# A change to a kernel

A Trainium2 kernel in Tile for eight cores. Each change is traced through the code before it is run; then its result is given, and at the end why.

## The inputs

From the reference program:

~~~python
kernel_name = 'mk_adj_preln_d1_adj_r2_580e47'
_drawn_inputs = setup_float32
def setup_float32(seed: int=0):
    np.random.seed(seed)
    _w = jnp.asarray
    def _rec_inputs():
        import jax
        import jax.numpy as jnp
        _gk = jax.random.key(0)
        x = -9.806e-05 + 1 * jax.random.normal(jax.random.fold_in(_gk, 1), (2048, 128), jnp.float32)
        _a = jax.random.bernoulli(jax.random.fold_in(_gk, 2), 0.0078125, (2048, 2048))
        _a = jnp.logical_or(_a, jnp.eye(2048, dtype=bool))
        _af = _a.astype(jnp.float32)
        _af = _af * jax.random.uniform(jax.random.fold_in(_gk, 3), (2048, 2048), jnp.float32, 0.05, 1)
        adj = _af
        return (x, adj)
    x, adj = _rec_inputs()
    def _L0_gnn_setup():
        import jax, jax.numpy as jnp
        import numpy as np
        N_NODE = 2048
        N_FEA_IN = 128
        N_FEA_OUT = 128
        key = jax.random.key(0)
        k_x, k_a, k_w, k_att = jax.random.split(key, 4)
        stdv_w = 1.0 / np.sqrt(N_FEA_OUT)
        stdv_a = 1.0 / np.sqrt(2 * N_FEA_OUT)
        X = jax.random.normal(k_x, (N_NODE, N_FEA_IN), dtype=jnp.float32)
        A = jax.random.uniform(k_a, (N_NODE, N_NODE), dtype=jnp.float32)
        W = jax.random.uniform(k_w, (N_FEA_IN, N_FEA_OUT), minval=-stdv_w, maxval=stdv_w, dtype=jnp.float32)
        a = jax.random.uniform(k_att, (1, 2 * N_FEA_OUT), minval=-stdv_a, maxval=stdv_a, dtype=jnp.float32)
        return {'X': X, 'A': A, 'W': W, 'a': a}
    _L0_gnn_all = _L0_gnn_setup()
    _L0_gnn_in = {k: v for k, v in _L0_gnn_all.items() if k in ('W', 'a')}
    del _L0_gnn_all
    return {'x': x, 'adj': adj, 'L0_gnn_W': _L0_gnn_in['W'], 'L0_gnn_a': _L0_gnn_in['a']}
def setup_float32(seed=0):
    import zlib
    import numpy as np
    out = dict(_drawn_inputs(seed))
    spreads = {}
    factors = {}
    for name, (base, spread) in spreads.items():
        noise = np.random.default_rng([zlib.crc32(name.encode()), seed]).standard_normal(out[name].shape)
        drawn = base * np.exp(spread * noise) if base else spread * noise
        out[name] = jnp.asarray(drawn.astype(out[name].dtype))
    for name, factor in factors.items():
        out[name] = (out[name] * factor).astype(out[name].dtype)
    return out
def setup_inputs():
    return {k: jnp.asarray(v).astype(jnp.bfloat16) for k, v in setup_float32(0).items()}
~~~

## The kernel

This version passes the check below.

~~~python
import concourse.bass as bass
from concourse import mybir
from concourse.libnrt import PhysicalAddress, get_dma_mask_from_physical, logical_to_physical_core_id
from concourse.masks import make_identity
A = mybir.AluOpType
AF = mybir.ActivationFunctionType
BF = mybir.dt.bfloat16
F32 = mybir.dt.float32
GROUPS = [list(range(8))]
CORES = ("core_a", "core_b", "hbm")
def input_shard_spec():
    return {"x": (CORES, None), "adj": (CORES, None)}
def kernel(tc, ins, outs):
    nc = tc.nc
    x, adj, W, a = ins["x"], ins["adj"], ins["L0_gnn_W"], ins["L0_gnn_a"]
    out = outs[0]
    NT = 16
    with (
        tc.sbuf_pool(name="sb", bufs=1) as p,
        tc.sbuf_pool(name="wk", bufs=3) as wk,
        tc.tile_pool(name="ps", bufs=1, space=bass.MemoryType.PSUM) as pp,
        tc.manual_schedule(),
    ):
        nc.scalar.preload_act_table_set("natural_log_exp_and_others")
        xs = p.tile([128, 2, 128], BF, name="xs")
        nc.sync.dma_start(out=xs[:].rearrange("p k f -> p (k f)"), in_=x.rearrange("(p k) f -> p (k f)", k=2))
        wt = p.tile([128, 128], BF, name="wt")
        nc.sync.dma_start(out=wt[:], in_=W[:, :])
        ar = p.tile([1, 256], BF, name="ar")
        nc.gpsimd.dma_start(out=ar[:], in_=a[:, :])
        adjv = adj.rearrange("(p k) i -> p k i", k=2)
        an = []
        for c in range(4):
            anc = p.tile([128, 2, 512], BF, name="an%d" % c)
            halves = [anc[:, k, :] for k in range(2)]
            if c == 0:
                halves = [p.tile([128, 512], BF, name="an0_%d" % k)[:] for k in range(2)]
                for k in range(2):
                    nc.sync.dma_start(out=halves[k], in_=adjv[:, k, 0:512])
            elif c < 3:
                nc.sync.dma_start(out=anc[:], in_=adjv[:, :, c * 512 : (c + 1) * 512])
            an.append([h.rearrange("p (r q m) -> p r q m", q=128, m=2) for h in halves])
        warm = p.tile([128, 128], BF, name="warm")
        nc.vector.memset(warm[:], 0.0)
        def pieces(r):
            if r == 3:
                return [slice(0, 256)]
            if r < 4:
                return [slice(0, 128), slice(128, 256)]
            return [slice(c, c + 64) for c in (0, 128, 64, 192)]
        slots = [range(0, 1), range(1, 3), range(3, 6), range(6, 8)]
        O = [p.tile([128, len(rs), 256], BF, name="O%d" % i) for i, rs in enumerate(slots)]
        for o in O:
            nc.vector.memset(o[:], 0.0)
        ident = p.tile([128, 128], BF, name="ident")
        make_identity(nc, ident[:])
        epst = p.tile([128, 1], F32, name="epst")
        nc.gpsimd.memset(epst[:], 1e-5)
        one1 = p.tile([1, 1], BF, name="one1")
        nc.gpsimd.memset(one1[:], 1.0)
        sall = p.tile([128, NT, 2], F32, name="sall")
        XW = p.tile([128, NT, 128], BF, name="XW")
        B0 = p.tile([128, 8, 128], BF, name="B0")
        B1 = [p.tile([128, 8, 64], BF, name="B1_%d" % h) for h in range(2)]
        with tc.collective(
            replica_groups=GROUPS, shared_outs=[sall[:], XW[:], B0[:], B1[0][:], B1[1][:], *(o[:] for o in O)], sems=8
        ) as cc:
            def bcast(k, dst, src):
                inc = cc.remote_dma_broadcast_einops(dst, src, remote_sem=cc.sems[k], repeat="R p f -> S p R f")
                cc.wait_inc(cc.sems[k], inc, acquire=[dst])
            psd = pp.tile([128, 128], F32, name="psd", tag="b")
            def spin(n, psd):
                for _ in range(n):
                    nc.tensor.matmul(psd[:], warm[:], warm[:], start=True, stop=True)
            AT = p.tile([128, NT, 256], BF, name="AT")
            psAs = {}
            def tpose(c, qs, ks=(0, 1)):
                if c not in psAs:
                    psAs[c] = pp.tile([128, 4, 256], BF, name="psA", tag=["t3", "m1", "b1", "m0"][c])
                for q in qs:
                    for k in ks:
                        nc.tensor.transpose(
                            psAs[c][:, q, k * 128 : (k + 1) * 128], an[c][k][:, q // 2, :, q % 2], ident[:]
                        )
            def tevac(c, copy):
                copy(out=AT[:, c * 4 : c * 4 + 4, :], in_=psAs[c][:])
            st = p.tile([128, 2, 6], F32, name="st")
            mv = p.tile([128, 2, 2], F32, name="mv")
            hb = [p.tile([128, 128], BF, name="hb%d" % t) for t in range(2)]
            hT = [p.tile([128, 128], BF, name="hT%d" % t) for t in range(2)]
            wT = p.tile([128, 128], BF, name="wT")
            acol = p.tile([128, 2], BF, name="acol")
            wa = p.tile([128, 2], BF, name="wa")
            rstd = p.tile([128, 2], F32, name="rstd")
            lnv = p.tile([128, 2], F32, name="lnv")
            so = p.tile([128, 2, 2], F32, name="so")
            for t in range(2):
                nc.vector.bn_stats(out=st[:, t, :], in_=xs[:, t, :])
            for t in range(2):
                nc.vector.bn_aggr(out=mv[:, t, :], in_=st[:, t, :])
            for t in range(2):
                nc.vector.tensor_scalar(
                    out=hb[t][:], in0=xs[:, t, :], scalar1=mv[:, t, 0:1], scalar2=0.0, op0=A.subtract, op1=A.max
                )
            spin(20, psd)
            psw = pp.tile([128, 128], BF, name="psw", tag="m0")
            nc.tensor.transpose(psw[:], wt[:], ident[:])
            nc.scalar.copy(out=wT[:], in_=psw[:])
            pst = [pp.tile([128, 128], BF, name="pst%d" % t, tag=["t0", "t2"][t]) for t in range(2)]
            psa = pp.tile([128, 4], F32, name="psa", tag="m1")
            for h in range(2):
                nc.tensor.matmul(psa[:, h : h + 1], ar[0:1, h * 128 : (h + 1) * 128], one1[:], start=True, stop=True)
            nc.scalar.copy(out=acol[:], in_=psa[:, 0:2])
            nc.scalar.activation(out=lnv[:], in_=mv[:, :, 1], func=AF.Ln, bias=epst[:])
            nc.scalar.activation(out=rstd[:], in_=lnv[:], func=AF.Exp, scale=-0.5)
            spin(2, psd)
            for t in range(2):
                nc.tensor.transpose(pst[t][:], hb[t][:], ident[:])
                nc.vector.tensor_copy(out=hT[t][:], in_=pst[t][:])
            psa2 = pp.tile([128, 4], F32, name="psa2", tag="b1")
            nc.tensor.matmul(psa2[:, 0:2], wT[:], acol[:], start=True, stop=True)
            nc.scalar.copy(out=wa[:], in_=psa2[:, 0:2])
            tpose(0, range(4), [0])
            psS = pp.tile([128, 2, 2], F32, name="psS", tag="t1")
            for t in range(2):
                nc.tensor.matmul(psS[:, t, :], hT[t][:], wa[:], start=True, stop=True)
            nc.vector.tensor_tensor(
                out=so[:], in0=psS[:], in1=rstd[:].unsqueeze(2).to_broadcast([128, 2, 2]), op=A.mult
            )
            bcast(0, sall[:].rearrange("p (r k) h -> p r (k h)", k=2), so[:].rearrange("p k h -> p (k h)"))
            nc.vector.memset(anc[0:1, 0, 0:1], 0.0)
            nc.sync.dma_start(out=anc[:], in_=adjv[:, :, 1536:])
            Po = p.tile([128, 2], BF, name="Po")
            nc.scalar.activation(out=Po[:], in_=so[:, :, 1], func=AF.Exp, scale=0.99)
            E2o = p.tile([128, 2], F32, name="E2o")
            nc.scalar.activation(out=E2o[:], in_=so[:, :, 1], func=AF.Exp, scale=0.01)
            tpose(0, range(4), [1])
            tevac(0, nc.vector.tensor_copy)
            psx = pp.tile([128, 2, 128], F32, name="psx", tag="t2")
            for t in range(2):
                nc.tensor.matmul(psx[:, t, :], hT[t][:], wt[:], start=True, stop=True)
            xwo = p.tile([128, 2, 128], BF, name="xwo")
            nc.vector.tensor_tensor(
                out=xwo[:], in0=psx[:], in1=rstd[:].unsqueeze(2).to_broadcast([128, 2, 128]), op=A.mult
            )
            tpose(1, range(4))
            tevac(1, nc.vector.tensor_copy)
            tpose(2, [0])
            Qb = p.tile([128, NT], BF, name="Qb")
            Qc = p.tile([128, NT], F32, name="Qc")
            Pe = p.tile([128, NT], F32, name="Pe")
            E2 = p.tile([128, NT], F32, name="E2")
            nc.scalar.activation(out=Qb[:], in_=sall[:, :, 0], func=AF.Exp, scale=0.99)
            nc.scalar.activation(out=Pe[:], in_=sall[:, :, 1], func=AF.Exp)
            nc.scalar.activation(out=E2[:], in_=sall[:, :, 1], func=AF.Exp, scale=0.01)
            nc.scalar.activation(out=Qc[:], in_=sall[:, :, 0], func=AF.Exp, scale=0.99)
            Qbc = p.tile([128, 2048], BF, name="Qbc")
            for c in range(4):
                psq = pp.tile([128, 512], F32, name="psq", tag=["t0", "t1", "t2", "b"][c])
                for q in range(4):
                    t = c * 4 + q
                    nc.tensor.matmul(
                        psq[:, q * 128 : (q + 1) * 128], Qb[:, t : t + 1].to_broadcast([128, 128]), ident[:],
                        start=True, stop=True,
                    )
                w = 256 if c == 0 else 512
                for o in range(0, 512, w):
                    nc.scalar.copy(out=Qbc[:, c * 512 + o : c * 512 + o + w], in_=psq[:, o : o + w])
            tpose(2, [1, 2, 3])
            Pbc = p.tile([128, 256], BF, name="Pbc")
            def pbc():
                psp = pp.tile([128, 256], F32, name="psp", tag="m1")
                for k in range(2):
                    nc.tensor.matmul(
                        psp[:, k * 128 : (k + 1) * 128], Po[:, k : k + 1].to_broadcast([128, 128]), ident[:],
                        start=True, stop=True,
                    )
                nc.scalar.copy(out=Pbc[:], in_=psp[:])
            G = p.tile([128, NT, 2048], BF, name="G")
            GT = p.tile([128, 2, NT, 128], BF, name="GT")
            order = [(0, 0, 2), (1, 0, 2), (0, 2, 4), (1, 2, 4), (0, 4, 8), (1, 4, 8), (2, 0, 8)]
            order += [(0, 8, 16), (1, 8, 16), (2, 8, 16)] + [(u, 0, 16) for u in range(3, NT)]
            for u, lo, hi in order:
                nc.vector.tensor_scalar(
                    out=G[:, u, lo * 128 : hi * 128], in0=Qbc[:, lo * 128 : hi * 128], scalar1=Pe[:, u : u + 1],
                    scalar2=E2[:, u : u + 1], op0=A.mult, op1=A.max,
                )
            psH = {}
            def mains(k, tiles, bank, lo=0, hi=128):
                w = hi - lo
                psm = pp.tile([128, 512], F32, name="psm", tag=bank)
                for u in range(NT):
                    for j, t in enumerate(tiles):
                        nc.tensor.matmul(
                            psm[:, j * w : (j + 1) * w], G[:, u, t * 128 : (t + 1) * 128],
                            AT[:, u, k * 128 + lo : k * 128 + hi],
                            start=u == 0 and j == 0, stop=u == NT - 1, skip_group_check=True,
                        )
                return psm
            class Unit:
                def __init__(self, psm, n, gt, att=None):
                    self.psm, self.n, self.gt = psm[:, :n], n, gt
                    tiles = [wk.tile([128, 512], F32, name=nm) for nm in ("ab", "rc", "sg")]
                    self.ab, self.rc, self.sg = (t[:, :n] for t in tiles)
                    self.att = wk.tile([128, 512], BF, name="att", bufs=4)[:, :n] if att is None else att
                def abs(self):
                    nc.scalar.activation(out=self.ab, in_=self.psm, func=AF.Abs)
                def ln(self):
                    nc.scalar.activation(out=self.rc, in_=self.ab, func=AF.Ln)
                def exp(self):
                    nc.scalar.activation(out=self.rc, in_=self.rc, func=AF.Exp, scale=-2.0)
                def mul(self):
                    nc.vector.tensor_tensor(out=self.sg, in0=self.psm, in1=self.gt, op=A.mult)
                def out(self):
                    nc.vector.scalar_tensor_tensor(
                        out=self.att, in0=self.rc, scalar=3e38, in1=self.sg, op0=A.min, op1=A.mult
                    )
            def gts(k, tiles):
                return GT[:, k, tiles[0] : tiles[-1] + 1, :].rearrange("p a b -> p (a b)")
            def evac(k, tiles, psm):
                un = Unit(psm, len(tiles) * 128, gts(k, tiles))
                for step in (un.abs, un.ln, un.exp, un.mul, un.out):
                    step()
                return un.att
            def bmm(tiles, att, psB):
                for j, t in enumerate(tiles):
                    nc.tensor.matmul(
                        psB[:], att[:, j * 128 : (j + 1) * 128], XW[:, t, :], start=t == 0, stop=t == NT - 1,
                    )
            def hmm(kk, Bh, h, part):
                for k, r in part:
                    if (k, h) not in psH:
                        psH[k, h] = pp.tile([128, 64], F32, name="psH", tag=["t2", "t3", "b", "t1"][2 * k + h])
                    nc.tensor.matmul(
                        psH[k, h][:], AT[:, 2 * r + kk, k * 128 : (k + 1) * 128], Bh(r),
                        start=kk == 0 and r == 0, stop=kk == 1 and r == 7, skip_group_check=True,
                    )
            def hmm0(part):
                for kr in part:
                    for h in range(2):
                        hmm(0, lambda r: B0[:, r, h * 64 : (h + 1) * 64], h, [kr])
            krs = [(k, r) for k in range(2) for r in range(8)]
            def bout(k, psB, lo, hi, sem, Ball):
                Bs = p.tile([128, hi - lo], BF, name="Bs%d" % sem)
                nc.vector.tensor_scalar(
                    out=Bs[:], in0=psB[:, lo:hi], scalar1=E2o[:, k : k + 1], scalar2=None, op0=A.mult
                )
                bcast(sem, Ball[:], Bs[:])
            g0 = [list(range(c * 4, c * 4 + 4)) for c in range(4)]
            g1 = g0[:3] + [[12, 13], [14], [15]]
            ps0 = [pp.tile([128, 512], F32, name="ps0_%d" % c, tag="t%d" % c) for c in range(4)]
            for n, (u, lo, hi) in enumerate(order):
                for t in range(lo, hi):
                    nc.tensor.matmul(
                        ps0[t // 4][:, (t % 4) * 128 : (t % 4 + 1) * 128], G[:, u, t * 128 : (t + 1) * 128],
                        AT[:, u, 0:128], start=u == 0 and t % 4 == 0, stop=u == NT - 1, skip_group_check=True,
                    )
                if n == 1:
                    pbc()
                    tevac(2, nc.scalar.copy)
                if 2 <= n < 6:
                    tpose(3, [n - 2])
                if n == 5:
                    tevac(3, nc.scalar.copy)
            bcast(1, XW[:].rearrange("p (r k) f -> p r (k f)", k=2), xwo[:].rearrange("p k f -> p (k f)"))
            for k in range(2):
                for t in range(NT):
                    nc.gpsimd.tensor_scalar(
                        out=GT[:, k, t, :], in0=Pbc[:, k * 128 : (k + 1) * 128], scalar1=Qc[:, t : t + 1],
                        scalar2=1.0, op0=A.mult, op1=A.max,
                    )
            psB0 = pp.tile([128, 128], F32, name="psB0", tag="b1")
            at0 = [evac(0, g0[c], ps0[c]) for c in range(4)]
            m = [mains(1, g1[0], "m0")]
            bmm(g0[0], at0[0], psB0)
            bmm(g0[1], at0[1], psB0)
            m.append(mains(1, g1[1], "m1"))
            bmm(g0[2], at0[2], psB0)
            bmm(g0[3], at0[3], psB0)
            bout(0, psB0, 0, 128, 2, B0)
            psB1 = pp.tile([128, 128], F32, name="psB1", tag="b1")
            at1 = [evac(1, g1[0], m[0])]
            m.append(mains(1, g1[2], "t0"))
            bmm(g1[0], at1[0], psB1)
            at1.append(evac(1, g1[1], m[1]))
            m.append(mains(1, g1[3], "t1"))
            at1.append(evac(1, g1[2], m[2]))
            bmm(g1[1], at1[1], psB1)
            m.append(mains(1, g1[4], "m0"))
            at1.append(evac(1, g1[3], m[3]))
            ma = mains(1, [15], "m1", 0, 64)
            mb = mains(1, [15], "t0", 64, 128)
            att15 = wk.tile([128, 512], BF, name="att", bufs=4)
            un = Unit(m[4], 128, gts(1, [14]))
            ua = Unit(ma, 64, GT[:, 1, 15, 0:64], att15[:, 0:64])
            ub = Unit(mb, 64, GT[:, 1, 15, 64:128], att15[:, 64:128])
            for step in (
                un.abs, un.ln, ua.abs, un.exp, ua.ln, ub.abs, ua.exp, ub.ln, ub.exp,
                un.mul, ua.mul, un.out, ub.mul, ua.out, ub.out,
            ):
                step()
            bmm(g1[2], at1[2], psB1)
            bmm(g1[3], at1[3], psB1)
            hmm0(krs[:4])
            bmm(g1[4], un.att, psB1)
            hmm0(krs[4:13])
            bmm(g1[5], att15, psB1)
            hmm0(krs[13:])
            for h in range(2):
                bout(1, psB1, h * 64, h * 64 + 64, 3 + h, B1[h])
            spin(20, pp.tile([128, 128], F32, name="psd2", tag="m0"))
            own = O[0][:, 0, :].rearrange("p (k f) -> p k f", k=2)
            for h in range(2):
                hmm(1, lambda r: B1[h][:, r, :], h, krs)
                for k in range(2):
                    fs = slice(h * 64, h * 64 + 64)
                    nc.vector.tensor_tensor(out=own[:, k, fs], in0=psH[k, h][:], in1=xs[:, k, fs], op=A.add)
            for arm in tc.SwitchCoreId([mybir.EngineType.Pool]):
                rank = arm.logical % 8
                base = arm.logical - rank
                phys = [logical_to_physical_core_id(base + r, arm.node_id_4) for r in range(8)]
                masks = [get_dma_mask_from_physical(phys[r], phys[0]) for r in range(8)]
                if rank:
                    dst = PhysicalAddress.from_phys(phys[0])
                    g = next(i for i, rs in enumerate(slots) if rank in rs)
                    for cols in pieces(rank):
                        cc.remote_dma(
                            O[g][:, rank - slots[g][0], cols], O[0][:, 0, cols], remote_sem=cc.sems[4 + g],
                            pid=dst.pnc, routing_id=dst.rid, dma_engine_mask=masks[rank],
                        )
                else:
                    for g, rs in list(enumerate(slots))[1:]:
                        inc = sum(bin(masks[r]).count("1") * len(pieces(r)) for r in rs)
                        cc.wait_inc(cc.sems[4 + g], inc, acquire=[O[g][:]])
            outv = out.rearrange("(r p k) f -> p r (k f)", p=128, k=2)
            for g, rs in enumerate(slots):
                nc.sync.dma_start(out=outv[:, rs[0] : rs[-1] + 1, :], in_=O[g][:])
~~~

## The check

Each version is built for the chip and then run in the instruction-level simulator with its race detector on. The run must end, and the outputs must be finite and agree with the reference within bounds. A version can fail by a data race, a semaphore race, a deadlock, NaN or inf, wrong values, a read of memory that it has not written, or a refusal by the build. The simulator fills memory that was never written with NaN and refuses most reads of bytes that still belong to an earlier tile. Tile gives a tile its slot at its first write; tiles of one tag take their slots in the order in which the code first writes them, while other ready work may be reordered; a deadlock over slots is found when the kernel is built.

## Change 1, to the kernel above

~~~diff
--- before.py
+++ after.py
@@ -163,9 +163,7 @@
                         psq[:, q * 128 : (q + 1) * 128], Qb[:, t : t + 1].to_broadcast([128, 128]), ident[:],
                         start=True, stop=True,
                     )
-                w = 256 if c == 0 else 512
-                for o in range(0, 512, w):
-                    nc.scalar.copy(out=Qbc[:, c * 512 + o : c * 512 + o + w], in_=psq[:, o : o + w])
+                nc.scalar.copy(out=Qbc[:, c * 512 : (c + 1) * 512], in_=psq[:])
             tpose(2, [1, 2, 3])
             Pbc = p.tile([128, 256], BF, name="Pbc")
             def pbc():
@@ -178,8 +176,8 @@
                 nc.scalar.copy(out=Pbc[:], in_=psp[:])
             G = p.tile([128, NT, 2048], BF, name="G")
             GT = p.tile([128, 2, NT, 128], BF, name="GT")
-            order = [(0, 0, 2), (1, 0, 2), (0, 2, 4), (1, 2, 4), (0, 4, 8), (1, 4, 8), (2, 0, 8)]
-            order += [(0, 8, 16), (1, 8, 16), (2, 8, 16)] + [(u, 0, 16) for u in range(3, NT)]
+            order = [(0, 0, 4), (1, 0, 4), (2, 0, 8), (3, 0, 8), (0, 4, 16), (1, 4, 16), (2, 8, 16), (3, 8, 16)]
+            order += [(u, 0, 16) for u in range(4, NT)]
             for u, lo, hi in order:
                 nc.vector.tensor_scalar(
                     out=G[:, u, lo * 128 : hi * 128], in0=Qbc[:, lo * 128 : hi * 128], scalar1=Pe[:, u : u + 1],
@@ -249,18 +247,20 @@
             g0 = [list(range(c * 4, c * 4 + 4)) for c in range(4)]
             g1 = g0[:3] + [[12, 13], [14], [15]]
             ps0 = [pp.tile([128, 512], F32, name="ps0_%d" % c, tag="t%d" % c) for c in range(4)]
+            begun = set()
             for n, (u, lo, hi) in enumerate(order):
                 for t in range(lo, hi):
                     nc.tensor.matmul(
                         ps0[t // 4][:, (t % 4) * 128 : (t % 4 + 1) * 128], G[:, u, t * 128 : (t + 1) * 128],
-                        AT[:, u, 0:128], start=u == 0 and t % 4 == 0, stop=u == NT - 1, skip_group_check=True,
-                    )
-                if n == 1:
+                        AT[:, u, 0:128], start=t // 4 not in begun, stop=u == NT - 1, skip_group_check=True,
+                    )
+                    begun.add(t // 4)
+                if n == 0:
                     pbc()
                     tevac(2, nc.scalar.copy)
-                if 2 <= n < 6:
-                    tpose(3, [n - 2])
-                if n == 5:
+                if n in (1, 3):
+                    tpose(3, [n - 1, n])
+                if n == 3:
                     tevac(3, nc.scalar.copy)
             bcast(1, XW[:].rearrange("p (r k) f -> p r (k f)", k=2), xwo[:].rearrange("p k f -> p (k f)"))
             for k in range(2):
~~~

### Trace

1. The hunks, in order.
 - Hunk 1: the evacuation of `psq` for c = 0 (tag `t0`) becomes one 512-column scalar copy instead of two of 256. c = 1..3 (tags `t1`, `t2`, `b`) keep 512 columns. Names `w` and `o` disappear from this scope.
 - Hunk 2: `order` is rewritten, which changes the vector writes into `G` and the PE consumption order.
 - Hunk 3: `begun` replaces `u == 0 and t % 4 == 0` as the start condition on `ps0` (tags `t0`..`t3`). `pbc()` (tag `m1`) and `tevac(2)` (reads tag `b1`) move to n = 0. `tpose(3, ...)` (tag `m0`) runs at n = 1 and 3, two q each. `tevac(3)` moves to n = 3.

2. Hunk 1, ranges. `Qbc[:, c * 512 : (c + 1) * 512]` gives 0:512, 512:1024, 1024:1536 and 1536:2048, the whole of the 2048-column tile. The source `psq[:]` is [128, 512] F32, 2048 bytes, one PSUM bank. All four matmuls of a chunk (q = 0..3) write columns 0:512 before the copy is emitted, so no unwritten column is read. ScalarE may read PSUM and write BF in SBUF.
 Do later lines use the removed names? `mains` sets its own `w = hi - lo`. The later uses of `o` are none; the generator `(o[:] for o in O)` ran earlier with its own scope. Nothing dangles.

3. Hunk 2, coverage of `order`. Each u must cover t = 0..15 exactly once.
 - u = 0: (0,4) and (4,16). u = 1: the same.
 - u = 2: (0,8) and (8,16). u = 3: the same.
 - u = 4..15: (0,16).
 The list has 8 + 12 = 20 entries, against 23 before. No tile is missed or added twice, so each of the 16 output tiles still sums 16 products.
 The vector loop and the PE loop walk the same list. Entry 0 writes `G[:, 0, 0:512]` from `Qbc[:, 0:512]`, which needs only copy c = 0. Entry 2 writes `G[:, 2, 0:1024]` and needs copies 0 and 1. Entry 4 writes `G[:, 0, 512:2048]` and needs copies 1, 2 and 3. All four copies are emitted before the vector loop, so each read has an earlier writer for the dependency tracking to order.
 `Pe` and `E2` are written whole by scalar activations before any of this.

4. Hunk 3, start flags. The question is whether some bank accumulates onto stale data, or loses a partial sum to a second start. Per bank:
 - n = 0, (0,0,4): t = 0 has 0 not in `begun`, so start is true for bank `t0`. `begun.add(0)` runs at once, inside the t loop, so t = 1, 2, 3 have start false.
 - n = 1, (1,0,4): all false; four accumulations.
 - n = 2, (2,0,8): t = 0..3 accumulate; t = 4 starts `t1` with u = 2; t = 5..7 are false.
 - n = 3, (3,0,8): all false.
 - n = 4, (0,4,16): t = 4..7 accumulate u = 0 onto u = 2 and 3; t = 8 starts `t2`, t = 12 starts `t3`.
 - n = 5 to 7: no starts.
 The Trainium skill's PSUM page states that a first matmul clears the written bits of the whole 2 KiB bank over the quadrants it writes, and that a later matmul without the flag overwrites where the bit is clear and adds where it is set. Output is 128 partitions, so all quadrants are cleared. Columns t % 4 = 1..3 therefore overwrite on first touch and add afterwards. Each bank gets exactly one start, on its first matmul, before any other column of that bank is touched. The old condition would have failed here for bank `t1`, whose u = 0 visit comes after u = 2 and 3; the new one matches the new order.
 Stop is set at u = 15, entry 19, the last visit to all tiles, so no accumulation follows it. The changed sum order for u only moves fp32 rounding.

5. Hunk 3, who owns the `ps0` banks before.
 - `t0`: psq c = 0, released by the scalar copy that n = 0 also needs through `G`.
 - `t1`: psq c = 1, released by copy 1. First ps0 write now at n = 2.
 - `t2`: psq c = 2, first ps0 write at n = 4.
 - `t3`: `psA[0]`, read by the vector `tevac(0)` well earlier.
 First writes of the ps0 tiles stay in code order 0, 1, 2, 3, after the previous tile of each tag. No holder of a tag waits for a matmul that follows its own successor.

6. Hunk 3, `pbc()` at n = 0. `psp` takes `m1`, formerly `psA[1]`, read by the vector `tevac(1, ...)` emitted before. `Po` is written by scalar earlier. Could an engine cycle form? PE at n = 0 waits on vector entry 0, which waits on scalar copy c = 0. Scalar reaches the Pbc copy only after all Qbc copies; those wait on psq matmuls, which stand before n = 0 on PE. The Pbc copy waits on PE work immediately after n = 0. No edge runs back. `Pbc` is then read by gpsimd in SBUF, emitted later.

7. `tevac(2, nc.scalar.copy)` at n = 0 reads `psA[2]`: q = 0 came from `tpose(2, [0])`, q = 1, 2, 3 from `tpose(2, [1, 2, 3])`, both before the loop. It writes `AT[:, 8:12, :]`, first read at u = 8, which is n = 12. The write precedes the read in code and is tracked.

8. `tpose(3, [n - 1, n])`: n = 1 gives [0, 1]; n = 3 gives [2, 3]. All four q and both k are written, 8 transposes, filling [128, 4, 256]. The condition `n == 3` for `tevac(3)` is a separate test after it in the same trip, so the copy comes after q = 2, 3. It writes `AT[:, 12:16, :]`, first read at u = 12, n = 16.
 `m0` was held by `psw`, read by scalar long before. The source `an[3]` waits on the fourth adjacency DMA, issued earlier on sync; that DMA depends on the vector memset of `anc`, not on this loop. Scalar, while holding `tevac(3)`, blocks nothing that n ≤ 3 on PE needs, since all Qbc copies and activations stand earlier in its queue.

9. Tags afterwards. `psB0` on `b1` follows the `tevac(2)` read; `mains(1, g1[0], "m0")` follows the `tevac(3)` read; `m1` follows the Pbc copy. All three releases now come earlier in code than before, and no new tile exists. PE writes to `m0` in mid-loop touch a bank that no other engine reads until the copy, so no bank collision arises. Semaphores and broadcasts are untouched: `bcast(1, ...)` still stands after the loop.

10. Weighing. The riskiest new access is t = 4 starting bank `t1` at u = 2 and u = 0 being added later; `start=t // 4 not in begun` with the immediate `begun.add(t // 4)` closes it. Coverage, transposes, slot order and engine order all close as well. The forecast is that the version passes.

Verdict before the run: it passes the check (chance of passing: 95 in 100).

### Result

The version passed the check.

## Why change 1 passed

A near version read memory that it had not written, or went out of bounds:

~~~text
concourse.bass_interp.WorkerFailure: Worker process crashed during simulation: 1 (exit code 1), 2 (exit code 1), 3 (exit code 1), 4 (exit code 1), 5 (exit code 1), 6 (exit code 1), 7 (exit code 1), 8 (exit code 1)
Worker 1 raised RuntimeError: Attempt to read data for psum tensor ps0_1_312 (id: 17) accessed memory that's potentially conflicting with
- psq_264 (line 159, id: 13)
(The other workers' errors are in this exception's `raised`, and on stderr.)
~~~

From that version to this one:

~~~diff
--- before.py
+++ after.py
@@ -248,10 +248,12 @@
             g1 = g0[:3] + [[12, 13], [14], [15]]
             ps0 = [pp.tile([128, 512], F32, name="ps0_%d" % c, tag="t%d" % c) for c in range(4)]
+            begun = set()
             for n, (u, lo, hi) in enumerate(order):
                 for t in range(lo, hi):
                     nc.tensor.matmul(
                         ps0[t // 4][:, (t % 4) * 128 : (t % 4 + 1) * 128], G[:, u, t * 128 : (t + 1) * 128],
-                        AT[:, u, 0:128], start=u == 0 and t % 4 == 0, stop=u == NT - 1, skip_group_check=True,
-                    )
+                        AT[:, u, 0:128], start=t // 4 not in begun, stop=u == NT - 1, skip_group_check=True,
+                    )
+                    begun.add(t // 4)
                 if n == 0:
                     pbc()
~~~

The place most likely to break is bank `t1`. In the new `order` its first visit is (2, 0, 8), and (0, 4, 16) comes two trips later. The line that keeps it right is `start=t // 4 not in begun`, with `begun.add(t // 4)` inside the t loop. The flag goes to t = 4 at u = 2, and u = 0 then adds to the sum.

The near version has the same `order` but the old `start=u == 0 and t % 4 == 0`. At n = 2 no matmul into `ps0_1` carries the flag. The previous tile of tag `t1` is `psq` for c = 1, and the message names that pair: a read for `ps0_1_312` against `psq_264`.

The deciding rule is the Trainium skill's PSUM page: without the flag a matmul adds where the written bit is set. Each of the four `psq` matmuls clears the whole bank, so only columns 384:512 keep set bits. The reading matmul is therefore likely t = 7. By the same rule, t = 4 at u = 0 would later carry the flag and discard the u = 2 and u = 3 sums, a chip fault with wrong values (not run).

The trace in hindsight. The forecast was right. Step 4 decided it: it walked the flags per bank and named `t1` as the bank the old condition breaks, which the near version's message bears out.

Step 1: "Names `w` and `o` disappear" is false for `o`; `for o in O:` still binds it.

Step 8: "the fourth adjacency DMA" is false; c = 0 issues two and c = 1, 2 one each, so it is the fifth.

Step 9: "All three releases now come earlier" is false. `pbc()` and `tevac(2)` follow 4 `ps0` matmuls in both versions. `tevac(3)` follows 24, against 16 before.

The result settles the doubts over slots, engine order and coverage.

To carry over. When a change reorders the loop that accumulates into PSUM with several column groups open at once in a bank, find the first matmul into each bank under the new order and check that it alone carries the start flag; a flag tied to an index such as `u == 0` can land after other partial sums.
